# Transformer tower with two attentions, product-key experts and MoE over four sequences

A Trainium2 kernel in raw Bass, and a series of changes to it. Each change is traced through the code, then its result is given.

The kernel embeds four sequences of 512 tokens, keeps the residual stream h in SBUF, and applies an attention, a product-key expert layer over sixteen 128-token tiles, a second attention and a sixteen-expert MoE. Each engine runs its own instruction stream, with `Fori` loops on all but the sync engine. The tensor engine multiplies and transposes into eight PSUM banks, the scalar engine copies and applies table functions, the vector engine normalises, selects and adds into h, and the pool engine gathers rows and computes powers. Counting semaphores such as `lnE.sb`, `uvpT_ps` and `y_add` order the engines against each other, and `dve.drain()` orders dependent vector instructions. The sync engine loads weights and stores each sequence once `seq_done` counts it.

## The inputs

The reference program's inputs, by name, type and shape:

~~~text
x: int32 [4, 512]
itok_BS_0_4999: int32 [4, 512]
fside_BS_numeric_value: float32 [4, 512]
mask_BS_i1_0: int32 [4, 512]
L0_tok_event_table: float32 [5000, 128]
L0_tok_value_table: float32 [1250, 128]
L0_tok_w1: float32 [1, 64]
L0_tok_b1: float32 [64]
L0_tok_w2: float32 [64, 128]
L0_tok_b2: float32 [128]
L0_attn_Wq: float32 [128, 128]
L0_attn_bq: float32 [128]
L0_attn_Wk: float32 [128, 128]
L0_attn_bk: float32 [128]
L0_attn_Wv: float32 [128, 128]
L0_attn_bv: float32 [128]
L0_attn_Wo: float32 [128, 128]
L0_attn_bo: float32 [128]
L0_ffn_Wq: float32 [128, 1024]
L0_ffn_bq: float32 [1024]
L0_ffn_keys: float32 [8, 2, 64, 64]
L0_ffn_w_down: float32 [4096, 128]
L0_ffn_w_up: float32 [4096, 128]
L1_attn_w_q: float32 [128, 512]
L1_attn_w_k: float32 [128, 512]
L1_attn_w_v: float32 [128, 512]
L1_attn_w_out: float32 [512, 128]
L1_attn_b_out: float32 [128]
L1_ffn_gate_weight: float32 [128, 16]
L1_ffn_w1: float32 [16, 128, 128]
L1_ffn_b1: float32 [16, 128]
L1_ffn_w2: float32 [16, 128, 128]
L1_ffn_b2: float32 [16, 128]
~~~

## The kernel

This version passes the check below. Parts that the changes do not touch are left out, as marked.

~~~python
import concourse.bass as bass
from concourse import mybir
from contextlib import ExitStack
def tower(nc, x_idx, val_idx, num_rows, mask_idx, event_table, value_table, tok_w1, tok_b1, tok_w2b2,
          a0_wqkv, a0_bqkv, a0_wo, a0_bo, pk_wqT, pk_bq, pk_keys, pk_down, pk_up,
          a1_wq, a1_wk, a1_wv, a1_wo, a1_bo, moe_gate, moe_w1, moe_b1, moe_w2, moe_b2, out):
    F32, BF16 = mybir.dt.float32, mybir.dt.bfloat16
    I32, U32 = mybir.dt.int32, mybir.dt.uint32
    ALU, ACT, AX = mybir.AluOpType, mybir.ActivationFunctionType, mybir.AxisListType
    ds = bass.ds
    P = 128
    B, S, D = 4, 512, 128
    TPB = S // P
    NT = B * TPB
    EPS = 1e-5
    HD = tok_w1.shape[0]
    H = 8
    UNITS = H * TPB
    DH0 = D // H
    AUG = 32
    HPG = P // AUG
    DH1 = 64
    HP = P // DH1
    PAIRS = H // HP
    NK, TOP = 64, 8
    HK = H * TOP
    NU, NV = 128, 32
    HALF = P // 2
    GT = 16
    GP = HALF // GT
    IG = 4
    NE, CAP = 16, S // 16 * 2
    EP = 32
    with ExitStack() as ctx:
        def sb(name, shape, dt=F32):
            return ctx.enter_context(nc.sbuf_tensor(name, shape, dt))
        def sem(name):
            return ctx.enter_context(nc.semaphore(name))
        bank = [ctx.enter_context(nc.psum_tensor(f"bank{i}", [P, 512], F32)) for i in range(2)]
        quad = ctx.enter_context(nc.psum_tensor("quad", [P, 4, 512], F32))
        bank += [quad[:, i, :] for i in range(4)]
        bank += [ctx.enter_context(nc.psum_tensor(f"bank{i}", [P, 512], F32)) for i in (6, 7)]
# ... lines 43 to 47 left out
        def h_tile(t):
            return h[:, ds(t * D, D)]
# ... lines 50 to 153 left out
            def __init__(self, n):
                self.var = sem(n + "_var_ready")
                self.rstd = sem(n + "_rstd_ready")
                self.xn = sem(n + "_xn_ready")
                self.ps = sem(n + "_xnT_in_psum")
                self.sb = sem(n + "_xnT_in_sbuf")
        lnB, lnC, lnD, lnE = LN("lnB"), LN("lnC"), LN("lnD"), LN("lnE")
        class ATT:
            def __init__(self, n, dh, ln):
                self.dh, self.ln = dh, ln
                self.chunks = H * dh // P
# ... lines 165 to 191 left out
        def _(sp):
            sp.dma_start(idx_e[:], x_idx).then_inc(ld_idx, 16)
            sp.dma_start(idx_v[:], val_idx).then_inc(ld_idx, 16)
            sp.dma_start(mask_i[:], mask_idx).then_inc(ld_tok, 16)
            sp.dma_start(num_b, num_rows.partition_broadcast(HD)).then_inc(ld_tok, 16)
            sp.dma_start(w1c[:], tok_w1).then_inc(ld_tok, 16)
            sp.dma_start(b1c[:], tok_b1).then_inc(ld_tok, 16)
            sp.dma_start(w2b2[:], tok_w2b2).then_inc(ld_tok, 16)
            sp.dma_start(wqkv0[:], a0_wqkv).then_inc(ld_a0, 16)
            sp.dma_start(bqkv0[:], a0_bqkv).then_inc(ld_a0, 16)
            sp.dma_start(wo0[:], a0_wo).then_inc(ld_a0, 16)
            sp.dma_start(bo0[:], a0_bo).then_inc(ld_a0, 16)
            sp.dma_start(region_down[:], pk_down).then_inc(ld_exp, 16)
            sp.dma_start(region_up[:], pk_up).then_inc(ld_exp, 16)
            sp.dma_start(bq_s[:], pk_bq).then_inc(ld_pk, 16)
            sp.dma_start(wq1[:], a1_wq).then_inc(ld_a1, 16)
            sp.dma_start(wk1[:], a1_wk).then_inc(ld_a1, 16)
            sp.dma_start(bo1[:], a1_bo).then_inc(ld_a1, 16)
            sp.dma_start(gate_w[:], moe_gate).then_inc(ld_moe, 16)
            sp.dma_start(b1e[:], moe_b1).then_inc(ld_moe, 16)
            sp.wait_ge(a0.add, B * TPB)
            sp.dma_start(region_v[:, 0:1024], pk_wqT).then_inc(ld_pk, 16)
            sp.dma_start(region_v[:, 1024:2048], pk_keys).then_inc(ld_pk, 16)
            sp.wait_ge(ffn_add, NT)
            sp.dma_start(wv1, a1_wv).then_inc(ld_a1, 16)
            sp.dma_start(region_iota[:, 512:1024], a1_wo).then_inc(ld_a1, 16)
            sp.dma_start(b2e, moe_b2).then_inc(ld_moe, 16)
            sp.dma_start(region_down[:, 0:2048], moe_w1).then_inc(ld_moe, 16)
            sp.dma_start(region_down[:, 2048:4096], moe_w2).then_inc(ld_moe, 16)
            for b in range(B):
                sp.wait_ge(seq_done, b + 1)
                sp.dma_start(out[b].rearrange("(j p) d -> p j d", p=P),
                             h[:, b * S:(b + 1) * S].rearrange("p (j d) -> p j d", j=TPB)).then_inc(out_dma, 16)
            sp.wait_ge(out_dma, 16 * B)
        @block.gpsimd
        def _(pool):
            pool.wait_ge(ld_idx, 32)
            for t in range(NT):
                for rows, idx, table in ((ev_rows, idx_e, event_table), (vv_rows, idx_v, value_table)):
                    nc.gpsimd.indirect_dma_start(
                        out=rows[:, t * D:(t + 1) * D], out_offset=None, in_=table,
                        in_offset=bass.IndirectOffsetOnAxis(ap=idx[:, t:t + 1].bitcast(U32), axis=0)).then_inc(gath, 16)
            nc.gpsimd.memset(ident[:], 0.0)
            nc.gpsimd.memset(ones[:], 1.0)
            nc.gpsimd.memset(mhalf[:], -0.5)
            nc.gpsimd.memset(phalf[:], 0.5)
            pool.drain()
            nc.gpsimd.affine_select(out=ident[:], in_=ident[:], compare_op=ALU.not_equal, fill=1.0, base=0,
                                    pattern=[[-1, P]], channel_multiplier=1).then_inc(consts, 1)
            nc.gpsimd.iota(iota_u, [[1, NU], [0, HALF]], base=0, channel_multiplier=0,
                           allow_small_or_imprecise_dtypes=True).then_inc(consts, 1)
            nc.gpsimd.iota(iota8[:], [[0, HK], [1, TOP]], base=0, channel_multiplier=0,
                           allow_small_or_imprecise_dtypes=True).then_inc(consts, 1)
            def rstd_step(ln, i, n):
                pool.wait_ge(ln.var, i + 1)
                nc.gpsimd.tensor_tensor(rstd[:, 0:n], veps[:, 0:n], mhalf[:, 0:n], ALU.pow).then_inc(ln.rstd, 1)
            with pool.Fori(0, B) as b:
                rstd_step(lnB, b, TPB)
                pool.wait_ge(sig2, b + 1)
                nc.gpsimd.tensor_tensor(st0[:, 2], st0[:, 1], phalf[:].rearrange("p (j h) -> p j h", j=TPB),
                                        ALU.pow).then_inc(sigma, 1)
            with pool.Fori(0, NT) as t:
                rstd_step(lnC, t, 1)
            with pool.Fori(0, B) as b:
                rstd_step(lnD, b, TPB)
            with pool.Fori(0, B) as b:
                rstd_step(lnE, b, TPB)
        @block.scalar
        def _(act):
            def copy_xnT(ln, i, n=S, src=None, dst=None):
                act.wait_ge(ln.ps, i + 1)
                nc.scalar.copy(xnT[:, 0:n] if dst is None else dst,
                               bank[7][:, 0:n]).then_inc(ln.sb, 1)
            def attention(a, b):
                def exp(s):
                    act.wait_ge(a.mx, b * UNITS + s + 1)
                    if s >= 3:
                        act.wait_ge(a.tr, b * UNITS + s - 2)
                    if s % H == 0:
                        act.wait_ge(a.norm, b * TPB + max(s // H - 1, 0))
                    nc.scalar.activation(e_sb[:, s % 3, :], bank[s % 2][:, :], ACT.Exp,
                                         bias=negmax[:, s % 4:s % 4 + 1],
                                         accum_out=rowsum[:, (s // H) % 2, s % H:s % H + 1]).then_inc(a.ex, 1)
                def expT(s):
                    act.wait_ge(a.tr, b * UNITS + s + 1)
                    if s >= 2:
                        act.wait_ge(a.pv, b * UNITS + s - 1)
                    nc.scalar.copy(eT_sb[:, s % 2, :], bank[2 + s % 2]).then_inc(a.ev[1], 1)
                def outT(j):
                    act.wait_ge(a.otp, b * TPB + j + 1)
                    nc.scalar.copy(oT_sb[:, 0:H * a.dh], bank[6][:, 0:H * a.dh]).then_inc(a.ots, 1)
                for s in range(UNITS + 6):
                    if s < UNITS:
                        exp(s)
                    if 0 <= s - 2 < UNITS and (s - 2) % 2:
                        expT(s - 2)
                    if s >= 13 and (s - 5) % H == 0:
                        outT((s - 5) // H - 1)
            act.wait_ge(ld_tok, 80)
            for b in range(B):
                nc.scalar.activation(tanhT[0:HD, b * S:(b + 1) * S], num_b[:, b * S:(b + 1) * S], ACT.Tanh,
                                     bias=b1c[:, 0:1], scale=w1c[:, 0:1]).then_inc(tanh_done, 1)
            with act.Fori(0, B) as b:
                copy_xnT(lnB, b)
                for j in range(TPB):
                    act.wait_ge(qkv_ps, b * TPB + j + 1)
                    nc.scalar.copy(qkv0[:, j, :], bank[j][:, 0:3 * D]).then_inc(qkv_sb, 1)
                act.wait_ge(nf, b + 1)
                nc.scalar.activation(st0[:, 6], st0[:, 5], ACT.Exp, scale=-1.0).then_inc(enf, 1)
                for n, dst in enumerate((qT0[:, 0], qT0[:, 1], kT0[:, 0], kT0[:, 1])):
                    act.wait_ge(augT_ps, b * 4 + n + 1)
                    nc.scalar.copy(dst, bank[n][:, :]).then_inc(augT_sb, 1)
                attention(a0, b)
            for n, (dst, src) in enumerate(((keyw, 0), (keyw, 1), (keyb, 2), (keyb, 3))):
                act.wait_ge(kw_ps, n + 1)
                nc.scalar.copy(dst[:, (src % 2) * 512:(src % 2) * 512 + 512], bank[src][:, :]).then_inc(kw_sb, 1)
            def relu_inner(t):
                act.wait_ge(vals_rdy, t * GP)
                for g in range(NV // IG):
                    act.wait_ge(in_ps, t * (NV // IG) + g + 1)
                    nc.scalar.activation(relu_in[:, IG * g:IG * g + IG, :],
                                         bank[g % 2][:, :].rearrange("p (v t) -> p v t", v=IG),
                                         ACT.Relu).then_inc(relu_rdy, 1)
            def softmax_exp(t):
                act.wait_ge(best, t + 1)
                nc.scalar.activation(pe_[:], pe_[:], ACT.Exp).then_inc(pexp, 1)
            def copy_xnT_tile(t):
                act.wait_ge(in_ps, t * (NV // IG))
                copy_xnT(lnC, t, P)
            def copy_uvpT(t):
                act.wait_ge(uvpT_ps, t + 1)
                act.wait_ge(onehot, t)
                for dst, c in ((uT, 1), (vT, 2), (pT, 3)):
                    for q in range(2):
                        last = nc.scalar.copy(dst[q * HALF:(q + 1) * HALF, :],
                                              bank[7][q * HALF:(q + 1) * HALF,
                                                      c * P + q * HALF:c * P + (q + 1) * HALF])
                last.then_inc(uvpT_sb, 1)
            copy_xnT_tile(0)
            relu_inner(0)
            softmax_exp(0)
            with act.Fori(0, NT - 1) as t:
                copy_uvpT(t)
                copy_xnT_tile(t + 1)
                relu_inner(t + 1)
                softmax_exp(t + 1)
            copy_uvpT(NT - 1)
            with act.Fori(0, B) as b:
                copy_xnT(lnD, b)
                for n in range(3 * PAIRS):
                    act.wait_ge(p1_ps, b * 3 * PAIRS + n + 1)
                    kind, c = n // PAIRS, n % PAIRS
                    src = bank[n % 4][:, :]
                    if kind == 0:
                        nc.scalar.mul(qT1[:, c, :], src, DH1 ** -0.5).then_inc(p1_sb, 1)
                    else:
                        nc.scalar.copy(kT1[:, c, :] if kind == 1 else v1[:, c, :], src).then_inc(p1_sb, 1)
                attention(a1, b)
            with act.Fori(0, B) as b:
                act.wait_ge(lnE.ps, b + 1)
                nc.scalar.copy(xnT[:], bank[7][:, :])
                nc.scalar.copy(xnT_all[:, ds(b * S, S)], bank[7][:, :]).then_inc(lnE.sb, 1)
            act.wait_ge(lg_exp_in, 1)
            nc.scalar.activation(logit, logit, ACT.Exp).then_inc(lg_exp, 1)
            act.wait_ge(affT_ps, 1)
            nc.scalar.copy(affT, bank[0][:, :]).then_inc(affT_sb, 1)
            act.wait_ge(gN_ps, 1)
            nc.scalar.copy(gN, bank[1][:, :]).then_inc(gN_rdy, 1)
            with act.Fori(0, B) as b:
                for e in range(NE):
                    act.wait_ge(hid_ps, b * NE + e + 1)
                    if e >= 2:
                        act.wait_ge(y_ps, b * NE + e - 1)
                    nc.scalar.activation(hidT[:, e % 2, :], bank[e % 2][:, :], ACT.Gelu_apprx_tanh,
                                         bias=b1e[:, e:e + 1]).then_inc(hid_sb, 1)
        @block.vector
        def _(dve):
            V = nc.vector
            def layer_norm(ln, i, first, n):
                for j in range(n):
                    V.bn_stats(stats[:, j, :], h_tile(first + j))
                dve.drain()
                for j in range(n):
                    V.bn_aggr(mv[:, j, :], stats[:, j, :])
                dve.drain()
                V.tensor_scalar(veps[:, 0:n], mv[:, 0:n, 1], EPS, None, ALU.add).then_inc(ln.var, 1)
                dve.wait_ge(ln.ps, i)
                dve.wait_ge(ln.rstd, i + 1)
                for j in range(n):
                    last = V.tensor_scalar(xn[:, j, :], h_tile(first + j), mv[:, j, 0:1], rstd[:, j:j + 1],
                                           ALU.subtract, ALU.mult)
                last.then_inc(ln.xn, 1)
            def attention(a, b):
                def rowmax(s):
                    dve.wait_ge(a.qk, b * UNITS + s + 1)
                    V.tensor_reduce(negmax[:, s % 4:s % 4 + 1], bank[s % 2][:, :], AX.X, ALU.max,
                                    negate=True).then_inc(a.mx, 1)
                def expT(s):
                    dve.wait_ge(a.tr, b * UNITS + s + 1)
                    if s >= 2:
                        dve.wait_ge(a.pv, b * UNITS + s - 1)
                    V.tensor_copy(eT_sb[:, s % 2, :], bank[2 + s % 2]).then_inc(a.ev[0], 1)
                def normalise(j):
                    dve.wait_ge(a.pv, b * UNITS + H * (j + 1))
                    V.reciprocal(rrec[:], rowsum[:, j % 2, :])
                    dve.drain()
                    dve.wait_ge(a.otp, b * TPB + j)
                    V.tensor_tensor(o_sb[:, 0:H * a.dh].rearrange("p (h d) -> p h d", h=H),
                                    bank[4 + j % 2][:, 0:H * a.dh].rearrange("p (h d) -> p h d", h=H),
                                    rrec[:].unsqueeze(2).to_broadcast([P, H, a.dh]),
                                    ALU.mult).then_inc(a.norm, 1)
                def residual(j):
                    dve.wait_ge(a.proj, b * TPB + j + 1)
                    t = b * TPB + j
                    V.tensor_tensor(h_tile(t), h_tile(t), bank[7][:, 0:D], ALU.add).then_inc(a.add, 1)
                for s in range(UNITS + 6):
                    if s < UNITS:
                        rowmax(s)
                    if 0 <= s - 2 < UNITS and (s - 2) % 2 == 0:
                        expT(s - 2)
                    if s >= 11 and (s - 3) % H == 0:
                        normalise((s - 3) // H - 1)
                    if s >= 13 and (s - 5) % H == 0:
                        residual((s - 5) // H - 1)
# ... lines 416 to 420 left out
            for b in range(B):
                span = slice(b * S, (b + 1) * S)
                dve.wait_ge(emb_ps, b + 1)
                V.tensor_tensor(h[:, span].rearrange("p (j d) -> p j d", j=TPB),
                                bank[b][:, :].rearrange("p (j d) -> p j d", j=TPB),
                                mask_f[:, b * TPB:(b + 1) * TPB].unsqueeze(2).to_broadcast([P, TPB, D]), ALU.mult)
                V.tensor_tensor(ev_rows[:, span], ev_rows[:, span], vv_rows[:, span], ALU.add)
                dve.drain()
                V.tensor_tensor(h[:, span], h[:, span], ev_rows[:, span], ALU.add)
            dve.drain()
            V.memset(q_aug, 0.0)
            V.memset(k_aug, 0.0)
            dve.drain()
            V.memset(k_aug[:, :, :, DH0 + 1:DH0 + 2], 1.0)
            with dve.Fori(0, B) as b:
                layer_norm(lnB, b, b * TPB, TPB)
                q4 = qkv0[:, :, 0:D].rearrange("p j (h d) -> p j h d", h=H)
                k4 = qkv0[:, :, D:2 * D].rearrange("p j (h d) -> p j h d", h=H)
                def wide(s):
                    return st0[:, s].unsqueeze(3).to_broadcast([P, TPB, H, DH0])
                dve.wait_ge(qkv_sb, b * TPB + TPB)
                V.tensor_reduce(st0[:, 0], q4, AX.X, ALU.add)
                V.tensor_tensor(sqr, k4, k4, ALU.mult)
                dve.drain()
# ... lines 445 to 454 left out
                dve.drain()
                V.tensor_scalar(st0[:, 1], st0[:, 1], 1.0 / DH0, EPS, ALU.mult, ALU.add).then_inc(sig2, 1)
                V.tensor_tensor(sqr, q4, q4, ALU.mult)
                V.tensor_copy(k_aug[:, :, :, 0:DH0], k4)
# ... lines 459 to 476 left out
                dve.drain()
                V.engine_nop().then_inc(aug, 1)
                attention(a0, b)
                dve.drain()
            dve.wait_ge(ld_pk, 48)
            V.tensor_copy(bqb_s, bq_s[:].unsqueeze(2).to_broadcast([P, H, P])).then_inc(bq_b, 1)
            def scores_to_sbuf(t):
                for q in range(2):
                    dve.wait_ge(sc_ps, t * 2 + q + 1)
                    V.tensor_tensor(sc[:, 4 * q:4 * q + 4].rearrange("p h a n -> p (h a n)"), bank[q][:, :],
                                    keyb[:, q * 512:(q + 1) * 512], ALU.add).then_inc(sc_sb, 1)
                dve.drain()
            def half_max():
                for n in range(2 * H):
                    V.max(m8[:, n // 2, n % 2, :], sc[:, n // 2, n % 2, :])
                dve.drain()
            def half_index():
                for n in range(2 * H):
                    V.max_index(i8[:, n // 2, n % 2, :], m8[:, n // 2, n % 2, :], sc[:, n // 2, n % 2, :])
                V.tensor_tensor(pair_s[:], m8[:, :, 0, :].unsqueeze(3).to_broadcast([P, H, TOP, TOP]),
                                m8[:, :, 1, :].unsqueeze(2).to_broadcast([P, H, TOP, TOP]), ALU.add)
                dve.drain()
            def pair_best():
                for n in range(H):
                    V.max(b8[:, n, :], pair_s[:, n].rearrange("p a b -> p (a b)"))
                dve.drain()
                V.tensor_tensor(pe_[:], b8[:], b8[:, :, 0:1].to_broadcast([P, H, TOP]),
                                ALU.subtract).then_inc(best, 1)
                for n in range(H):
                    V.max_index(bi[:, n, :], b8[:, n, :], pair_s[:, n].rearrange("p a b -> p (a b)"))
                dve.drain()
            def expert_numbers(t):
# ... lines 509 to 528 left out
                for q in range(2):
                    V.scalar_tensor_tensor(uvp[:, 0, q], ij[:, 0], 2.0, jhi[:], ALU.mult, ALU.add)
                    V.scalar_tensor_tensor(uvp[:, 1, q], jhi[:], -float(NV), ij[:, 1], ALU.mult, ALU.add)
                dve.drain()
                for q in range(2):
                    last = V.tensor_tensor(uvp[:, 2, q].rearrange("p (h k) -> p h k", h=H), pe_[:],
                                           pz[:, 1].unsqueeze(2).to_broadcast([P, H, TOP]), ALU.mult)
                last.then_inc(uvp_rdy, 1)
            def one_hots(t):
                dve.wait_ge(uvpT_sb, t + 1)
                V.tensor_copy(psp[:, 0], pT[:])
                V.tensor_tensor(one_u, iota_u, uT[:].unsqueeze(1).to_broadcast([P, NU, HALF]), ALU.is_equal)
                dve.drain()
                V.tensor_tensor(pres[:, 0], pT[:], psp[:, 0], ALU.subtract)
                V.tensor_tensor(one_v[:], iota_u[:, 0:NV, :], vT[:].unsqueeze(1).to_broadcast([P, NV, HALF]),
                                ALU.is_equal)
                dve.drain()
                V.tensor_copy(psp[:, 1], pres[:, 0])
                dve.drain()
                V.tensor_tensor(psp[:, 2], pres[:, 0], psp[:, 1], ALU.subtract)
                dve.drain()
                for s in range(3):
                    last = V.tensor_tensor(w_v[:, s], one_v[:], psp[:, s].unsqueeze(1).to_broadcast([P, NV, HALF]),
                                           ALU.mult)
                last.then_inc(onehot, 1)
            def weigh(t, c):
                dve.wait_ge(g_ps, t * GP + c + 1)
                if c == 0:
                    dve.wait_ge(relu_rdy, (t + 1) * (NV // IG))
                for q in range(2):
                    span = slice(q * HALF + c * GT, q * HALF + (c + 1) * GT)
                    last = V.tensor_tensor(vals[:, :, span], relu_in[:, :, span],
                                           quad[:, 2 * (c % 2) + q, :].rearrange("p (t v) -> p v t", v=NV), ALU.mult)
                last.then_inc(vals_rdy, 1)
            def ffn_residual(t):
                dve.wait_ge(ffn_ps, t + 1)
                V.tensor_tensor(h_tile(t), h_tile(t), bank[6][:, 0:D], ALU.add).then_inc(ffn_add, 1)
            dve.wait_ge(kw_sb, 4)
            dve.wait_ge(consts, 3)
# ... lines 568 to 586 left out
            one_hots(NT - 1)
            for c in range(GP):
                weigh(NT - 1, c)
            ffn_residual(NT - 1)
            dve.drain()
            with dve.Fori(0, B) as b:
                layer_norm(lnD, b, b * TPB, TPB)
                attention(a1, b)
                dve.drain()
            with dve.Fori(0, B) as b:
                layer_norm(lnE, b, b * TPB, TPB)
            V.memset(aff, 0.0)
            dve.wait_ge(lg_ps, B)
            l3 = logit.rearrange("p j b e -> p (j b) e")
            V.tensor_copy(l3, bank[0][:, 0:NT * NE].rearrange("p (n e) -> p n e", n=NT))
            dve.drain()
            V.tensor_reduce(rmax[:, 0], l3, AX.X, ALU.max)
            dve.drain()
            V.tensor_tensor(l3, l3, rmax[:, 0].unsqueeze(2).to_broadcast([P, NT, NE]),
                            ALU.subtract).then_inc(lg_exp_in, 1)
            dve.wait_ge(lg_exp, 1)
            V.tensor_reduce(rmax[:, 0], l3, AX.X, ALU.add)
            dve.drain()
            V.reciprocal(rmax[:, 1], rmax[:, 0])
            dve.drain()
            V.tensor_tensor(aff.rearrange("p j b e -> p (j b) e")[:, :, 0:NE], l3,
                            rmax[:, 1].unsqueeze(2).to_broadcast([P, NT, NE]), ALU.mult).then_inc(aff_rdy, 1)
            dve.wait_ge(affT_sb, 1)
            for r in range(CAP // 8):
                src = work if r else affT
                V.max(top8[:], src)
                dve.drain()
# ... lines 619 to 621 left out
            dve.drain()
            V.tensor_tensor(gT, gT, affT, ALU.mult).then_inc(gT_rdy, 1)
            dve.wait_ge(gN_rdy, 1)
            for b in range(B):
                dve.wait_ge(b2_ps, b + 1)
                V.tensor_tensor(h[:, b * S:(b + 1) * S], h[:, b * S:(b + 1) * S], bank[2 + b],
                                ALU.add).then_inc(b2_add, 1)
            dve.drain()
            with dve.Fori(0, B) as b:
                for e in range(NE):
                    dve.wait_ge(y_ps, b * NE + e + 1)
                    for j in range(TPB):
                        last = V.scalar_tensor_tensor(h_tile(b * TPB + j), bank[2 + e % 2][:, j * D:(j + 1) * D],
                                                      gN[:, ds(b * EP + j * P + e, 1)], h_tile(b * TPB + j),
                                                      ALU.mult, ALU.add)
                    last.then_inc(y_add, 1)
                    dve.drain()
                V.engine_nop().then_inc(seq_done, 1)
        @block.tensor
        def _(pe):
            mm, tp = nc.tensor.matmul, nc.tensor.transpose
            def transpose_xn(ln, i, n=TPB):
                pe.wait_ge(ln.xn, i + 1)
                for j in range(n):
                    last = tp(bank[7][:, j * P:(j + 1) * P], xn[:, j, :], ident[:])
                last.then_inc(ln.ps, 1)
            def attention(a, b, logits, v_rhs, wo, bo):
                def pv(s):
                    j, hd = s // H, s % H
                    pe.wait_ge(a.ev[s % 2], b * (UNITS // 2) + s // 2 + 1)
                    if hd == 0 and j >= 2:
                        pe.wait_ge(a.norm, b * TPB + j - 1)
                    for c in range(TPB):
                        last = mm(bank[4 + j % 2][:, hd * a.dh:(hd + 1) * a.dh], eT_sb[:, s % 2, c * P:(c + 1) * P],
                                  v_rhs(c, hd), start=(c == 0), stop=(c == TPB - 1))
                    last.then_inc(a.pv, 1)
                def expT(s):
                    pe.wait_ge(a.ex, b * UNITS + s + 1)
                    if s >= 2:
                        pe.wait_ge(a.ev[s % 2], b * (UNITS // 2) + s // 2)
                    for c in range(TPB):
                        last = tp(bank[2 + s % 2][:, c * P:(c + 1) * P], e_sb[:, s % 3, c * P:(c + 1) * P], ident[:])
                    last.then_inc(a.tr, 1)
                def outT(j):
                    pe.wait_ge(a.norm, b * TPB + j + 1)
                    pe.wait_ge(a.ots, b * TPB + j)
                    for c in range(a.chunks):
                        last = tp(bank[6][:, c * P:(c + 1) * P], o_sb[:, c * P:(c + 1) * P], ident[:])
                    last.then_inc(a.otp, 1)
                def project(j):
                    pe.wait_ge(a.ots, b * TPB + j + 1)
                    pe.wait_ge(a.add, b * TPB + j)
                    for c in range(a.chunks):
                        mm(bank[7][:, 0:D], oT_sb[:, c * P:(c + 1) * P], wo(c), start=(c == 0), stop=False)
                    mm(bank[7][:, 0:D], ones[0:1, :], bo, start=False, stop=True).then_inc(a.proj, 1)
                for s in range(UNITS + 6):
                    if s < UNITS:
                        if s >= 2:
                            pe.wait_ge(a.ex, b * UNITS + s - 1)
                        logits(s)
                    if 0 <= s - 2 < UNITS:
                        expT(s - 2)
                    if 0 <= s - 3 < UNITS:
                        pv(s - 3)
                    if s >= 12 and (s - 4) % H == 0:
                        outT((s - 4) // H - 1)
                    if s >= 13 and (s - 5) % H == 0:
                        project((s - 5) // H - 1)
            pe.wait_ge(ld_tok, 80)
            pe.wait_ge(tanh_done, B + 1)
            for b in range(B):
                for j in range(TPB):
                    last = mm(bank[b][:, j * D:(j + 1) * D], tanhT[:, b * S + j * P:b * S + (j + 1) * P], w2b2[:],
                              start=True, stop=True)
                last.then_inc(emb_ps, 1)
            pe.wait_ge(consts, 1)
            pe.wait_ge(ld_a0, 64)
            def logits0(b):
                def f(s):
                    j, hd = s // H, s % H
                    r = slice((hd % HPG) * AUG, (hd % HPG + 1) * AUG)
                    mm(bank[s % 2][:, :], qT0[r, hd // HPG, j * P:(j + 1) * P], kT0[r, hd // HPG, :],
                       start=True, stop=True).then_inc(a0.qk, 1)
                return f
            with pe.Fori(0, B) as b:
                transpose_xn(lnB, b)
                pe.wait_ge(lnB.sb, b + 1)
                for j in range(TPB):
                    mm(bank[j][:, 0:3 * D], xnT[:, j * P:(j + 1) * P], wqkv0[:], start=True, stop=False)
                    mm(bank[j][:, 0:3 * D], ones[0:1, :], bqkv0[:], start=False, stop=True).then_inc(qkv_ps, 1)
                pe.wait_ge(qkv_sb, b * TPB + TPB)
                pe.wait_ge(aug, b + 1)
# ... lines 714 to 724 left out
            for k, lhs in enumerate((wqT_s, bqb_s)):
                for q in range(2):
                    for n in range(H // 2):
                        hd = q * (H // 2) + n
                        last = mm(bank[2 * k + q][:, n * P:(n + 1) * P], lhs[:, hd, :], keys_s[:, hd, :],
                                  start=True, stop=True)
                    last.then_inc(kw_ps, 1)
            pe.wait_ge(kw_sb, 4)
            pe.wait_ge(ld_exp, 32)
            def scores(t):
                pe.wait_ge(lnC.sb, t + 1)
                pe.wait_ge(relu_rdy, t * (NV // IG))
                for q in range(2):
                    mm(bank[q][:, :], xnT[:, 0:P], keyw[:, q * 512:(q + 1) * 512],
                       start=True, stop=True).then_inc(sc_ps, 1)
            def inner(t):
                for g in range(NV // IG):
                    if g < 2:
                        pe.wait_ge(sc_sb, t * 2 + g + 1)
                    else:
                        pe.wait_ge(relu_rdy, t * (NV // IG) + g - 1)
                    for q in range(IG):
                        last = mm(bank[g % 2][:, q * P:(q + 1) * P], wd[:, IG * g + q, :], xnT[:, 0:P],
                                  start=True, stop=True)
                    last.then_inc(in_ps, 1)
            def transpose_uvp(t):
                pe.wait_ge(lnC.sb, t + 1)
                pe.wait_ge(uvp_rdy, t + 1)
                for n in range(3):
                    last = tp(bank[7][:, (n + 1) * P:(n + 2) * P], uvp[:, n].rearrange("p q k -> p (q k)"), ident[:])
                last.then_inc(uvpT_ps, 1)
            def spread(t):
                pe.wait_ge(onehot, t + 1)
                for c in range(GP):
                    if c >= 2:
                        pe.wait_ge(vals_rdy, t * GP + c - 1)
                    for i in range(GT):
                        for q in range(2):
                            rows = slice(q * HALF, (q + 1) * HALF)
                            tok = c * GT + i
                            for s in range(3):
                                last = mm(quad[:, 2 * (c % 2) + q, i * NV:(i + 1) * NV], one_u[rows, :, tok],
                                          w_v[rows, s, :, tok], start=(s == 0), stop=(s == 2))
                    last.then_inc(g_ps, 1)
            def combine(t):
                pe.wait_ge(vals_rdy, (t + 1) * GP)
                pe.wait_ge(ffn_add, t)
                for v in range(NV):
                    last = mm(bank[6][:, 0:D], vals[:, v, :], wu[:, v, :], start=(v == 0), stop=(v == NV - 1))
                last.then_inc(ffn_ps, 1)
            transpose_xn(lnC, 0, 1)
            scores(0)
            inner(0)
            with pe.Fori(0, NT - 1) as t:
                transpose_uvp(t)
                pe.wait_ge(uvpT_sb, t + 1)
                transpose_xn(lnC, t + 1, 1)
                scores(t + 1)
                spread(t)
                inner(t + 1)
                combine(t)
            transpose_uvp(NT - 1)
# ... lines 787 to 789 left out
            def logits1(s):
                j, hd = s // H, s % H
                r = slice((hd % HP) * DH1, (hd % HP + 1) * DH1)
                mm(bank[s % 2][:, :], qT1[r, hd // HP, j * P:(j + 1) * P], kT1[r, hd // HP, :],
                   start=True, stop=True).then_inc(a1.qk, 1)
            with pe.Fori(0, B) as b:
                transpose_xn(lnD, b)
                pe.wait_ge(lnD.sb, b + 1)
                for n in range(3 * PAIRS):
# ... lines 799 to 801 left out
                    if kind == 2:
                        last = mm(bank[n % 4][:, :], xnT[:, c * P:(c + 1) * P], wv1, start=True, stop=True)
                    else:
                        last = mm(bank[n % 4][:, :], (wq1, wk1)[kind][:, c * P:(c + 1) * P], xnT[:],
                                  start=True, stop=True)
                    last.then_inc(p1_ps, 1)
                pe.wait_ge(p1_sb, b * 3 * PAIRS + 3 * PAIRS)
                attention(a1, b, logits1, lambda c, hd: v1[:, c, hd * DH1:(hd + 1) * DH1],
                          lambda c: wo1[:, c, :], bo1[:])
            pe.wait_ge(ld_moe, 80)
            with pe.Fori(0, B) as b:
                pe.wait_ge(lnE.sb, b)
                transpose_xn(lnE, b)
                pe.wait_ge(lnE.sb, b + 1)
                for j in range(TPB):
                    last = mm(bank[0][:, ds(b * NE + j * B * NE, NE)], xnT[:, j * P:(j + 1) * P], gate_w[:],
                              start=True, stop=True)
                last.then_inc(lg_ps, 1)
            pe.wait_ge(aff_rdy, 1)
            for j in range(TPB):
                last = tp(bank[0][:, j * P:(j + 1) * P], aff[:, j].rearrange("p b e -> p (b e)"), ident[:])
            last.then_inc(affT_ps, 1)
# ... lines 824 to 827 left out
            for b in range(B):
                for j in range(TPB):
                    last = mm(bank[2 + b][:, j * D:(j + 1) * D], gT[b * EP:(b + 1) * EP, j * P:(j + 1) * P],
                              b2e[b * EP:(b + 1) * EP, :], start=True, stop=True)
                last.then_inc(b2_ps, 1)
            pe.wait_ge(gN_rdy, 1)
            with pe.Fori(0, B) as b:
                def up(e):
                    if e >= 2:
                        pe.wait_ge(hid_sb, b * NE + e - 1)
                    mm(bank[e % 2][:, :], w1e[:, e, :], xnT_all[:, ds(b * S, S)], start=True, stop=True).then_inc(hid_ps, 1)
                def down(e):
                    pe.wait_ge(hid_sb, b * NE + e + 1)
                    if e >= 2:
                        pe.wait_ge(y_add, b * NE + e - 1)
                    else:
                        pe.wait_ge(b2_add, B)
                    for j in range(TPB):
                        last = mm(bank[2 + e % 2][:, j * D:(j + 1) * D], hidT[:, e % 2, j * P:(j + 1) * P], w2e[:, e, :],
                                  start=True, stop=True)
                    last.then_inc(y_ps, 1)
                pe.wait_ge(y_add, b * NE)
                up(0)
                for e in range(NE):
                    if e + 1 < NE:
                        up(e + 1)
                    down(e)
_OUT = ((4, 512, 128), "float32")
def kernel(**inputs):
    import numpy as np
    import concourse.bacc as bacc
    from concourse.bass_utils import run_bass_kernel_spmd
    g = {k: np.asarray(v) for k, v in inputs.items()}
    P, H, NK = 128, 8, 64
# ... lines 862 to 899 left out
    aps = {k: nc.dram_tensor("in_" + k, a.shape, mybir.dt.from_np(a.dtype), kind="ExternalInput").ap()
           for k, a in arrays.items()}
    out = nc.dram_tensor("out_0", _OUT[0], mybir.dt.float32, kind="ExternalOutput").ap()
# ... lines 903 to 906 left out
~~~

## The check

Each version is built for the chip and then run in the instruction-level simulator with its race detector on. The run must end, and the outputs must be finite and agree with the reference within bounds. A version can fail by a data race (a PSUM bank conflict among them), a semaphore race, a deadlock, NaN or inf, wrong values, a read of memory that it has not written, or a refusal by the build. The simulator fills memory that was never written with NaN and refuses most reads of bytes that still belong to an earlier tile.

## Change 1, to the kernel above

~~~diff
--- before.py
+++ after.py
@@ -349,7 +349,6 @@
                 attention(a1, b)
             with act.Fori(0, B) as b:
                 act.wait_ge(lnE.ps, b + 1)
-                nc.scalar.copy(xnT[:], bank[7][:, :])
                 nc.scalar.copy(xnT_all[:, ds(b * S, S)], bank[7][:, :]).then_inc(lnE.sb, 1)
             act.wait_ge(lg_exp_in, 1)
             nc.scalar.activation(logit, logit, ACT.Exp).then_inc(lg_exp, 1)
@@ -538,7 +537,6 @@
                 dve.wait_ge(uvpT_sb, t + 1)
                 V.tensor_copy(psp[:, 0], pT[:])
                 V.tensor_tensor(one_u, iota_u, uT[:].unsqueeze(1).to_broadcast([P, NU, HALF]), ALU.is_equal)
-                dve.drain()
                 V.tensor_tensor(pres[:, 0], pT[:], psp[:, 0], ALU.subtract)
                 V.tensor_tensor(one_v[:], iota_u[:, 0:NV, :], vT[:].unsqueeze(1).to_broadcast([P, NV, HALF]),
                                 ALU.is_equal)
@@ -635,8 +633,9 @@
                                                       gN[:, ds(b * EP + j * P + e, 1)], h_tile(b * TPB + j),
                                                       ALU.mult, ALU.add)
                     last.then_inc(y_add, 1)
-                    dve.drain()
-                V.engine_nop().then_inc(seq_done, 1)
+                    if e == NE - 1:
+                        dve.drain()
+                        V.engine_nop().then_inc(seq_done, 1)
         @block.tensor
         def _(pe):
             mm, tp = nc.tensor.matmul, nc.tensor.transpose
~~~

The change removes the lnE copy into xnT and the first drain in one_hots, and keeps the final vector loop's drain only after the last expert. Two things are to be checked: whether the write of psp[:, 0] is complete when the pres[:, 0] subtraction reads it, and whether xnT holds the lnE values that the gate_w matmuls need.

`V.tensor_copy(psp[:, 0], pT[:])` writes `psp[:, 0]`, the `one_u` comparison follows, and then the subtraction into `pres[:, 0]` reads `psp[:, 0]`. The removed `dve.drain()` stood between writer and reader. The wait on `uvpT_sb` comes before the copy, and the next drain comes after the subtraction. The Trainium skill's Vector page states that a same-engine read after a write is not made safe by the pipeline flush between instructions, so the read of `psp` races with its write. That page also reports that one intervening Vector instruction removed the stale reads it measured. `one_u` is such an instruction, so the rule broken is the check's; no harm on a chip is shown.

`xnT` last receives `copy_xnT(lnD, b)` at b = 3, so the gate matmuls would use stale tokens for all four sequences. The final loop also lets expert e + 1 read `h_tile` undrained. Both faults come later: the vector stream reaches `one_hots` before `layer_norm(lnE, b, b * TPB, TPB)` and before the expert loop. The race on `psp` is met first.

Verdict: it fails with a data race.

Result: the version failed with a data race.

~~~text
RaceCondition: Single-core race (core 0)
READ(psp) without proper synchronization with prior op WRITE(psp) which is DVE instruction #478, but this READ is only synchronized with DVE instructions through #476.
Prior Instruction I-1461 : DVE TensorCopy wait:S[uvpT_in_sbuf]>=R[DVE_tmp_1443] out=[dt.bfloat16@psp_set:[[192, 128], [1, 64]]] in=[dt.float32@pT_set:[[64, 128], [1, 64]]] 
Current Instruction I-1463 : DVE TensorTensor out=[dt.float32@pres_set:[[128, 128], [1, 64]]] in=[dt.float32@pT_set:[[64, 128], [1, 64]], dt.bfloat16@psp_set:[[192, 128], [1, 64]]] op=AluOpType.subtract 
~~~

## Change 2, to the kernel above

~~~diff
--- before.py
+++ after.py
@@ -320,7 +320,6 @@
                 copy_xnT(lnC, t, P)
             def copy_uvpT(t):
                 act.wait_ge(uvpT_ps, t + 1)
-                act.wait_ge(onehot, t)
                 for dst, c in ((uT, 1), (vT, 2), (pT, 3)):
                     for q in range(2):
                         last = nc.scalar.copy(dst[q * HALF:(q + 1) * HALF, :],
@@ -347,10 +346,10 @@
                     else:
                         nc.scalar.copy(kT1[:, c, :] if kind == 1 else v1[:, c, :], src).then_inc(p1_sb, 1)
                 attention(a1, b)
-            with act.Fori(0, B) as b:
+            for b in range(B):
                 act.wait_ge(lnE.ps, b + 1)
                 nc.scalar.copy(xnT[:], bank[7][:, :])
-                nc.scalar.copy(xnT_all[:, ds(b * S, S)], bank[7][:, :]).then_inc(lnE.sb, 1)
+                nc.scalar.copy(xnT_all[:, b * S:(b + 1) * S], bank[7][:, :]).then_inc(lnE.sb, 1)
             act.wait_ge(lg_exp_in, 1)
             nc.scalar.activation(logit, logit, ACT.Exp).then_inc(lg_exp, 1)
             act.wait_ge(affT_ps, 1)
~~~

The change removes the wait on onehot from copy_uvpT and unrolls the scalar engine's lnE loop with static slices of xnT_all. Two things are to be checked: whether uvpT_ps at t + 1 implies that one_hots(t - 1) has finished reading uT, vT and pT, and whether the unrolled loop keeps the same slices and the same lnE.ps and lnE.sb counts.

`transpose_uvp(t)` raises `uvpT_ps` to t + 1. On the tensor engine it follows `spread(t - 1)`, whose first line waits for `onehot` at t: for t = 1 to 14 that spread is in the previous trip, and `transpose_uvp(15)` after the loop follows `spread(14)`. At t = 0 the removed wait asked for 0.

`onehot` reaches t on the last `w_v` multiply of `one_hots(t - 1)`. That function reads `uT` before its first drain and finishes with `vT` and `pT` before its second, while the `w_v` multiplies follow all four drains. So the reads precede `onehot`, which precedes the transposes, which precede `uvpT_ps` at t + 1. The scalar copies cannot overwrite tiles still being read.

`ds(b * S, S)` starts at 512b and covers 512 columns, exactly `b * S:(b + 1) * S` for b = 0 to 3. The unrolled loop waits for `lnE.ps` at 1, 2, 3 and 4 and increments `lnE.sb` four times, once per sequence, on the same second copy. The tensor engine's waits at b and b + 1 meet the same counts.

Verdict: it passes the check.

Result: the version passed the check.

## Change 3, to the kernel above

~~~diff
--- before.py
+++ after.py
@@ -748,7 +748,6 @@
                                   start=True, stop=True)
                     last.then_inc(in_ps, 1)
             def transpose_uvp(t):
-                pe.wait_ge(lnC.sb, t + 1)
                 pe.wait_ge(uvp_rdy, t + 1)
                 for n in range(3):
                     last = tp(bank[7][:, (n + 1) * P:(n + 2) * P], uvp[:, n].rearrange("p q k -> p (q k)"), ident[:])
~~~

The change removes the wait on lnC.sb from transpose_uvp and leaves its wait on uvp_rdy. Two things are to be checked: whether the tensor engine has already waited for lnC.sb at t + 1 before every call of transpose_uvp(t), the last call included, and whether no scalar read of bank[7] can still be running when those transposes write it.

`scores(t)` opens with `pe.wait_ge(lnC.sb, t + 1)`. `scores(0)` stands before the loop, and trip t, from 0 to 14, calls `scores(t + 1)` after `transpose_uvp(t)`. So `transpose_uvp(0)` follows a wait for 1, each later call in the loop follows the previous trip's wait for t + 1, and `transpose_uvp(15)` after the loop follows the wait for 16 in trip 14. All sixteen calls find the count already met.

On the scalar engine two functions of this phase read `bank[7]`. `copy_xnT` for tile t reads columns 0 to 127 and raises `lnC.sb` to t + 1 on completion, which `scores(t)` waited for. `copy_uvpT(t - 1)` reads columns 128 to 511 and raises `uvpT_sb` to t on its last copy. Trip t - 1 waited for that count before `transpose_xn(lnC, t, 1)`, hence before `transpose_uvp(t)`.

The next scalar read of the bank is `copy_uvpT(t)`, which waits for `uvpT_ps` at t + 1, the count these very transposes raise. No scalar read of `bank[7]` is running while they write, so the bank rule is kept.

Verdict: it passes the check.

Result: the version passed the check.

## Change 4, to the kernel above

~~~diff
--- before.py
+++ after.py
@@ -635,8 +635,9 @@
                                                       gN[:, ds(b * EP + j * P + e, 1)], h_tile(b * TPB + j),
                                                       ALU.mult, ALU.add)
                     last.then_inc(y_add, 1)
-                    dve.drain()
-                V.engine_nop().then_inc(seq_done, 1)
+                    if e == NE - 1:
+                        dve.drain()
+                        V.engine_nop().then_inc(seq_done, 1)
         @block.tensor
         def _(pe):
             mm, tp = nc.tensor.matmul, nc.tensor.transpose
~~~

The change runs the drain in the final vector loop only after the last expert of each sequence, just before seq_done is incremented, instead of after every expert. Two things are to be checked: whether each h_tile sum written for expert e is complete when expert e + 1 reads it, and whether seq_done rises only after all writes to that sequence's h.

For each expert the vector engine issues four `V.scalar_tensor_tensor` instructions, j = 0 to 3, each reading and rewriting `h_tile(b * TPB + j)`. Expert e + 1 does the same on the same tiles, and the removed `dve.drain()` stood between them. What is left is the wait on `y_ps`, raised by `down`. At b = 0, `down(1)` waits for `hid_sb` at 2 and `b2_add` at 4, and not for `y_add`, so `y_ps` at 2 says nothing about expert 0's sum. Expert 1 at j = 0 therefore reads `h` unordered against expert 0's write: a data race.

The Trainium skill's Vector page asks for a semaphore on a same-engine read after a write, but reports that one intervening Vector instruction removed the stale reads it measured. Three stand here, so the rule broken is the check's; no harm on a chip is shown.

At e = 15 a drain comes before the `V.engine_nop()` that raises `seq_done`, once per sequence. That place holds, but the race on `h` is met at the second expert of sequence 0.

Verdict: it fails with a data race.

Result: the version failed with a data race.

~~~text
RaceCondition: Single-core race (core 0)
READ(h) without proper synchronization with prior op WRITE(h) which is DVE instruction #2200, but this READ is only synchronized with DVE instructions through #2199.
Prior Instruction I-2028 : DVE TensorScalarPtr out=[dt.float32@h_set:R[DVE_tmp_2026][[2048, 128], [1, 128]]] in=[dt.float32@quad_set:[[2048, 128], [1, 128]], dt.float32@region_a_set:R[DVE_tmp_2035][[4096, 128], [1, 1]], dt.float32@h_set:R[DVE_tmp_2026][[2048, 128], [1, 128]]] op0=AluOpType.mult reverse0=False op1=AluOpType.add reverse1=False apply_transpose=False is_tensor_scalar_addr=False is_scalar_tensor_tensor=True is_tensor_tensor_scan=False negate_second_output=False 
[cut]
~~~
